# A change to a kernel

A Trainium2 kernel in raw Bass. Each change is traced through the code before it is run; then its result is given, and at the end why.

## The inputs

From the reference program:

~~~python
kernel_name = 'mk_adj_resnorm_d2_adj_r2_625ab3'
~~~

The reference program's inputs, by name, type and shape:

~~~text
x: float32 [8, 1024, 256]
adj: float32 [8, 1024, 1024]
L0_gnn_W1: float32 [512, 256]
L0_gnn_b1: float32 [512]
L0_gnn_gamma: float32 [512]
L0_gnn_beta: float32 [512]
L0_gnn_W2: float32 [256, 512]
L0_gnn_b2: float32 [256]
L1_gnn_W: float32 [256, 512]
~~~

## The kernel

This version passes the check below. Parts that the changes do not touch are left out, as marked.

~~~python
from contextlib import ExitStack
import concourse.bass as bass
from concourse import mybir
F32 = mybir.dt.float32
F32R = mybir.dt.float32r
BF16 = mybir.dt.bfloat16
ALU = mybir.AluOpType
ACT = mybir.ActivationFunctionType
P = 128
NORM_EPS = 1e-5
DEG_EPS = 1e-6
TINY = 1.1754944e-38
PRODUCT_BANKS = {
    "S1": (0, 1, 2, 3, 4, 5, 7, 6),
    "S2": (2, 3, 4, 5),
    "P": (0, 6, 2, 0, 6, 4, 2, 0),
    "M": (1, 7, 3, 1, 7, 5, 3, 1),
    "Q": (6, 7, 4, 5, 6, 7, 4, 5),
    "S3": (0, 1, 2, 3, 4, 5, 0, 1),
    "S4": (2, 3, 4, 5, 0, 1, 2, 3),
    "V": (4, 0, 2, 4, 0, 2, 4, 0),
    "VM": (5, 1, 3, 5, 1, 3, 5, 1),
    "L": (2, 3, 4, 5, 0, 1, 2, 3),
}
SPLIT = 4096.0
ROUND_DOWN = 1.0 - 0.5 / SPLIT
TRANSPOSE_BANKS = (6, 7)
N_BANKS = 8
Q_FIRST = 5
ROW_BANKS = (0, 1)
ROW_BEHIND = 0
T_SLOTS = 3
FIRST_DN_AT = (4, 6)
X1_SLOTS = 3
H_EARLY = 5
X1_IN_H = 6
DN_IN_Q = {5: (0,), 6: (1,)}
DN_BEFORE = {4: (4,), 5: (5,), 7: (6,)}
def graph_net(nc, x, adj, W1, b1, gamma, beta, W2, b2, WL, out):
    B, C, D = x.shape
    DH = W1.shape[0]
    NT = C // P
    ND = D // P
    NH = DH // P
    CH = 512
    NCH = C // CH
    assert NCH == 2 and NT == 8 and ND == 2 and NH == 4
    Q = 32
    NB = P // Q
    RB = C // NB
    assert RB == Q * NT
    DP = D + 2
    YP = 2 * D + 1
    NJ = NCH * NH
    NSQ = NCH * (NH - 1)
    BETWEEN = {1: ("gamma",), NT - 3: ("W1", "W1"), NT - 2: ("W2", "W2"), NT - 1: ("WL", "WL")}
    N_SIDE = TRANSPOSE_BANKS[0]
    set_of = {}
    def add_set(name, part):
        tb = TRANSPOSE_BANKS[0 if name == "bW2" else len(set_of) % 2]
        set_of[name, part] = tb, sum(other == tb for other, _ in set_of.values())
# ... lines 62 to 71 left out
    IN_B = 16 * NB
# ... lines 73 to 76 left out
    def add_job(stage, tile):
        if stage in PRODUCT_BANKS:
            bank = PRODUCT_BANKS[stage][tile]
        else:
            bank = TRANSPOSE_BANKS[turn[0] % 2]
            turn[0] += 1
        bank_of[stage, tile] = bank
        nth[stage, tile] = fills[bank]
        fills[bank] += 1
    for e in range(NT):
        add_job("S1", e)
    for j in range(NCH * ND):
        add_job("S2", j)
# ... lines 90 to 94 left out
    for stage in ("S3", "S4"):
        for e in range(NT):
            add_job(stage, e)
    for i in range(NT + 1):
        if i < NT:
            add_job("TX", i)
        if i > 0:
            add_job("V", i - 1)
            add_job("VM", i - 1)
    for i in range(NT):
        add_job("L", i)
    ctx = ExitStack()
    with ctx:
        at = [(nc.sbuf_base + 63) // 64 * 64]
        def place(name, shape, dt, offset=None):
            n = 4 if dt != BF16 else 2
            for d in shape[1:]:
                n *= d
            if offset is None:
                offset = at[0]
                at[0] += (n + 63) // 64 * 64
            return nc.alloc_sbuf_tensor_at(name, shape, dt, offset=offset), offset, offset + (n + 63) // 64 * 64
        raw, raw_at, _ = place("raw", [P, NT, C], F32)
        H, H_at, _ = place("H", [P, NT, C], F32R)
        adjT, _, _ = place("adjT", [P, NT, C], F32)
        HT, HT_at, _ = place("HT", [P, NT, C], F32R)
        x_hi, _, _ = place("x_hi", [P, NT, DP], F32R)
        x_lo, x_lo_at, _ = place("x_lo", [P, NT, D], F32R)
        m_hi, m_hi_at, _ = place("m_hi", [P, NT, D], F32R)
        m_lo, m_lo_at, _ = place("m_lo", [P, NT, D], F32R)
        x_in, _, _ = place("x_in", [P, NT, D], F32)
        xres, xres_at, _ = place("xres", [P, NT, D], F32)
        w_row, _, _ = place("w_row", [P, C], F32)
        W1_high, _, _ = place("W1_high", [P, ND, DH], F32R)
        W1_low, _, _ = place("W1_low", [P, ND, DH], F32R)
        W1_cross, _, _ = place("W1_cross", [P, ND, DH], F32R)
        gW2T, _, _ = place("gW2T", [P, NH, D + 1], F32)
        WLT, _, _ = place("WLT", [P, ND, 2 * D], F32)
        ssum_0, _, _ = place("ssum_0", [P, CH], F32)
        b2_row, _, _ = place("b2_row", [P, D], F32)
        bW2_row, _, _ = place("bW2_row", [P, D], F32)
        q_f32, q_at, _ = place("q_f32", [P, 2, D], F32)
        ident, _, _ = place("ident", [P, P], F32)
        small, _, _ = place("small", [P, 24, NT], F32)
        z_high, _, nxt = place("z_high", [P, ND, C], F32R, raw_at)
        z_f32, _, _ = place("z_f32", [P, ND, C], F32, nxt)
        z_low, _, nxt = place("z_low", [P, ND, C], F32R, nxt)
        z_cross, _, nxt = place("z_cross", [P, ND, C], F32R, nxt)
        hpre, hpre_at, nxt = place("hpre", [P, T_SLOTS, CH], F32, nxt)
        ssum_1, _, nxt = place("ssum_1", [P, CH], F32, nxt)
        ssum = (ssum_0, ssum_1)
        hT, _, _ = place("hT", [P, NH, C], F32, m_hi_at)
        assert nxt <= raw_at + 4 * NT * C
        adjB, _, _ = place("adjB", [P, NT, NB, RB], F32, raw_at)
        diagonals, _, nxt = place("diagonals", [P, NT, P], F32, raw_at)
        ones, _, _ = place("ones", [P, P], F32, nxt)
        yv, _, nxt = place("yv", [P, NT, YP], F32, HT_at)
        o_f32, _, nxt = place("o_f32", [P, 2, D], F32, nxt)
        unread_Q, _, _ = place("unread_Q", [P, C], BF16, hpre_at + 4 * CH * (T_SLOTS - 1))
        unread, _, _ = place("unread", [P, C], BF16, q_at)
        WL_high, _, nxt = place("WL_high", [P, ND, 2 * D], F32R, x_lo_at)
        WL_low, _, nxt = place("WL_low", [P, ND, 2 * D], F32R, nxt)
        assert nxt <= x_lo_at + 4 * NT * D
        WL_cross = [x_hi[:, 2 * d:2 * d + 2, 0:D] for d in range(ND)]
        x1_high = [x_hi[:, 2 * ND + n, 0:D] for n in range(X1_SLOTS)]
        x1_low, _, nxt = place("x1_low", [P, X1_SLOTS, D], F32R, H_at + 4 * C * X1_IN_H)
        x1_cross, _, nxt = place("x1_cross", [P, X1_SLOTS, D], F32R, nxt)
        assert nxt <= H_at + 4 * C * NT and 2 * ND + X1_SLOTS <= NT
        W1n, _, nxt = place("W1n", [P, NH, D], F32, m_hi_at)
        W2n, _, nxt = place("W2n", [P, ND, DH], F32, nxt)
        WLn, _, nxt = place("WLn", [P, ND, 2 * D], F32, nxt)
        beta_row, _, nxt = place("beta_row", [P, DH], F32, nxt)
        bW2_wide, _, nxt = place("bW2_wide", [P, ND, P], F32, nxt)
        gamma_n, _, nxt = place("gamma_n", [P, P], F32, nxt)
        mean_n, _, nxt = place("mean_n", [P, P], F32, nxt)
        assert nxt <= m_lo_at + 4 * NT * D and m_lo_at == m_hi_at + 4 * NT * D
        W2_mean, W2_sum = ssum_0[:, 0:D], ssum_0[:, D:2 * D]
        W1T, _, _ = place("W1T", [P, ND, DH], F32, xres_at)
        def col(n):
            return small[:, n, :]
        (dn, dn_pos, dn_safe, dn_inv, rDn, be_safe, rBe, deg_safe, rdeg, std_h, rstd_h, std_1, rstd_1,
         std_o, rstd_o, gb, shift_1, shift_o) = (col(n) for n in (*range(16), 18, 19))
        gamma_c, b1_c, bW2_c, eps_c = gb[:, 0:NH], gb[:, NH:2 * NH], small[:, 20, 0:ND], small[:, 16, 0:1]
        zero_c = small[:, 23, 0:1]
        stats, _, _ = place("stats", [P, NT, 6], F32)
        mv, _, _ = place("mv", [P, 3, NT, 2], F32)
        assert NT >= 2 * NH and at[0] <= nc.sbuf_usable_end, (at[0], nc.sbuf_usable_end)
        psum = ctx.enter_context(nc.psum_tensor("bank", [P, N_BANKS, 512], F32))
        banks = [psum[:, n, :] for n in range(N_BANKS)]
        def sem(name):
            return ctx.enter_context(nc.semaphore(name))
        bank_full = [sem(f"bank_full{n}") for n in range(N_BANKS)]
        bank_empty = [sem(f"bank_empty{n}") for n in range(N_BANKS)]
        raw_loaded = [sem(f"raw_loaded{n}") for n in range(NT // 2)]
        adjB_loaded = [sem(f"adjB_loaded{n}") for n in range(NT)]
        first_rows_loaded = [sem(f"first_rows_loaded{n}") for n in range(NT)]
        first_x_loaded = [sem(f"first_x_loaded{n}") for n in range(NT // 2)]
        adjT_ready, first_x_hi = (sem(n) for n in ("adjT_ready", "first_x_hi"))
        x_loaded, w_loaded, W2_loaded, W1_loaded, WL_loaded, gamma_loaded, beta_loaded, bias_loaded, table_loaded = (
            sem(n) for n in ("x_loaded", "w_loaded", "W2_loaded", "W1_loaded", "WL_loaded",
                              "gamma_loaded", "beta_loaded", "bias_loaded",
                              "table_loaded"))
        row_stored, row_loaded = sem("row_stored"), sem("row_loaded")
        ones_set, diagonals_done, row_full = sem("ones_set"), sem("diagonals_done"), sem("row_full")
        first_row_done = sem("first_row_done")
        rDn_dram = nc.dram_tensor("rDn_row", [C], F32)
        ident_zero, ident_ready, zero_ready, eps_ready, ones_ready, x_split, x_hi_done, xb_part, xb_ready = (
            sem(n) for n in ("ident_zero", "ident_ready", "zero_ready", "eps_ready", "ones_ready", "x_split", "x_hi_done",
                             "xb_part", "xb_ready"))
        q_hi_done, q_split, y_ones = (sem(n) for n in ("q_hi_done", "q_split", "y_ones"))
        H_ready, HT_ready, dn_ready, rDn_part, rDn_ready = (
            sem(n) for n in ("H_ready", "HT_ready", "dn_ready", "rDn_part", "rDn_ready"))
        be_done, rBe_ready, m_hi_done = (sem(n) for n in ("be_done", "rBe_ready", "m_hi_done"))
        relu_done, squared, squares_summed, msq_done = (
            sem(n) for n in ("relu_done", "squared", "squares_summed", "msq_done"))
# ... lines 210 to 229 left out
        def bank(stage, tile):
            return banks[bank_of[stage, tile]]
        def full(stage, tile, b):
            n = bank_of[stage, tile]
            return bank_full[n], b * fills[n] + (setup_fills[n] + nth[stage, tile] + 1)
        def emptied(stage, tile, b):
            n = bank_of[stage, tile]
            return bank_empty[n], b * fills[n] + (setup_empties[n] + nth[stage, tile] + 1)
        def free(stage, tile, b):
            n = bank_of[stage, tile]
            return bank_empty[n], b * fills[n] + (setup_empties[n] + nth[stage, tile])
        def set_full(name, part):
            tb, turn = set_of[name, part]
            return bank_full[tb], turn + 1
        def set_empty(name, part):
            tb, turn = set_of[name, part]
            return bank_empty[tb], turn + 1
        def set_bank(name, part):
            return banks[set_of[name, part][0]]
        def fills_bank(ins, stage, tile):
            ins.then_inc(bank_full[bank_of[stage, tile]], 1)
        def empties_bank(ins, stage, tile):
            ins.then_inc(bank_empty[bank_of[stage, tile]], 1)
        def over_graphs(eng, graph):
            with eng.Fori(0, B - 1) as b:
                graph(b, True)
            graph(B - 1, False)
        def store_run(queue, t, a):
            n = a * RB + t * Q
            queue.dma_start(out[B - 1, n:n + Q, :], xres[a * Q:(a + 1) * Q, t, :]).then_inc(out_stored, 16)
        block = ctx.enter_context(nc.Block())
        @block.sync
        def _(sp):
            def load_graph(b):
                for j in range(NT // 2):
                    if j == 0:
                        sp.wait_ge(*full("M", NJ - 1, b - 1))
                    elif j == NT // 2 - 1:
                        sp.wait_ge(*full("Q", NT - 1, b - 1))
                        sp.wait_ge(dn_ready, b * NT + len(DN_IN_Q))
                    for a in range(NB):
                        sp.dma_start(raw[a * Q:(a + 1) * Q, 2 * j:2 * j + 2, :],
                                     adj[b, a * RB + 2 * j * Q:a * RB + (2 * j + 2) * Q, :]
                                     .rearrange("(t r) e -> r t e", r=Q)).then_inc(raw_loaded[j], 16)
            def load_first_rows(t):
                sp.dma_start(raw[:, t, :], adj[0, t * P:(t + 1) * P, :]).then_inc(first_rows_loaded[t], 16)
            def load_first_x(j):
                sp.dma_start(x_in[:, 2 * j:2 * j + 2, :],
                             x[0, 2 * j * P:(2 * j + 2) * P, :].rearrange("(t p) d -> p t d", p=P))\
                  .then_inc(first_x_loaded[j], 16)
            def load_adjB(b, t):
                rows = adj[b, :, :].rearrange("(k t r) e -> t r k e", k=NB, t=NT)
                for a in range(NB):
                    sp.dma_start(adjB[a * Q:(a + 1) * Q, t, :, :], rows[t, :, :, a * RB:(a + 1) * RB])\
                      .then_inc(adjB_loaded[t], 16)
            def load_x(b):
                for a in range(NB):
                    sp.dma_start(x_in[a * Q:(a + 1) * Q, :, :],
                                 x[b, a * RB:(a + 1) * RB, :].rearrange("(t r) d -> r t d", r=Q)).then_inc(x_loaded, 16)
            def load_w(b):
                sp.dma_start(w_row[:, :], adj[b, 0, :].partition_broadcast(P)).then_inc(w_loaded, 16)
# ... lines 291 to 342 left out
        def _(pool):
            nc.gpsimd.memset(ident[:, :], 0.0).then_inc(ident_zero, 1)
            nc.gpsimd.memset(x_hi[:, :, D:DP].bitcast(F32), 1.0).then_inc(ones_ready, 1)
            nc.gpsimd.memset(eps_c, NORM_EPS).then_inc(eps_ready, 1)
            nc.gpsimd.memset(zero_c, 0.0).then_inc(zero_ready, 1)
# ... lines 348 to 350 left out
            pool.wait_ge(ident_zero, 1)
            nc.gpsimd.affine_select(out=ident[:, :], in_=ident[:, :], compare_op=ALU.not_equal, fill=1.0,
                                    base=0, pattern=[[-1, P]], channel_multiplier=1).then_inc(ident_ready, 1)
            def split_x(b):
                pool.wait_ge(x_hi_done, b)
                for t in range(NT):
                    nc.gpsimd.tensor_tensor(x_lo[:, t, :], x_in[:, t, :], x_hi[:, t, 0:D].bitcast(F32), ALU.subtract)\
                      .then_inc(x_split, 1)
            pool.wait_ge(W2T_scaled, NH // 2)
            for part in range(NH // 2):
                pool.wait_ge(*set_empty("W2", part))
            for k in range(1, NH):
                if k > 1:
                    pool.wait_ge(W2_summed, k - 1)
                nc.gpsimd.tensor_tensor(W2_sum, gW2T[:, 0, 0:D] if k == 1 else W2_sum, gW2T[:, k, 0:D], ALU.add)\
                  .then_inc(W2_summed, 1)
            pool.wait_ge(W2_mean_done, 1)
# ... lines 368 to 370 left out
            def residual(b):
                for t in range(NT):
                    nc.gpsimd.tensor_tensor(xres[:, t, :], x_in[:, t, :], x_in[:, t, :], ALU.add).then_inc(xb_part, 1)
                add_b2(b)
            def add_b2(b):
                for t in range(NT):
                    pool.wait_ge(xb_part, b * NT + t + 1)
                    nc.gpsimd.tensor_tensor(xres[:, t, :], xres[:, t, :], b2_row[:, :], ALU.add).then_inc(xb_ready, 1)
            def shift_of(norm, which, rstd, shift, scaled, done, i, b):
                pool.wait_ge(rstd_done[norm], b * NT + i + 1)
                nc.gpsimd.tensor_tensor(shift[:, i:i + 1], mv[:, which, i, 0:1], rstd[:, i:i + 1], ALU.mult)                  .then_inc(scaled, 1)
                pool.wait_ge(scaled, b * NT + i + 1)
                nc.gpsimd.tensor_tensor(shift[:, i:i + 1], zero_c, shift[:, i:i + 1], ALU.subtract).then_inc(done, 1)
            def graph(b, more, first=False):
# ... lines 385 to 390 left out
                for j in range(NJ):
                    if j % NH > 0:
                        pool.wait_ge(squared, b * NJ + j + 1)
                        if j % NH > 1:
                            pool.wait_ge(squares_summed, b * NSQ + j // NH * (NH - 1) + j % NH - 1)
                        nc.gpsimd.tensor_tensor(ssum[j // NH][:, :], ssum[j // NH][:, :], hpre[:, j % T_SLOTS, :], ALU.add)\
                          .then_inc(squares_summed, 1)
                for i in range(NT):
                    pool.wait_ge(q_hi_done, b * NT + i + 1)
                    nc.gpsimd.tensor_tensor(x_lo[:, i, :], q_f32[:, i % 2, :], x_hi[:, i, 0:D].bitcast(F32),
                                            ALU.subtract).then_inc(q_split, 1)
                if first:
# ... lines 403 to 414 left out
                def take_x1_cross(i):
                    pool.wait_ge(*emptied("TX", i, b))
                    n = i % X1_SLOTS
                    nc.gpsimd.tensor_tensor(x1_cross[:, n, :], x1_high[n].bitcast(F32),
                                            x1_low[:, n, :].bitcast(F32), ALU.subtract).then_inc(x1_cross_done, 1)
# ... lines 420 to 437 left out
        def _(act):
# ... lines 439 to 444 left out
            def split_x_hi(b):
                act.wait_ge(x_loaded, b * IN_B)
                nc.scalar.activation(x_hi[:, :, 0:D], x_in[:, :, :], ACT.Copy).then_inc(x_hi_done, 1)
            def split_first_x_hi(j):
                act.wait_ge(first_x_loaded[j], 16)
                nc.scalar.activation(x_hi[:, 2 * j:2 * j + 2, 0:D], x_in[:, 2 * j:2 * j + 2, :], ACT.Copy)\
                  .then_inc(first_x_hi, 1)
            def take_weight(name, part, target):
                act.wait_ge(*set_full(name, part))
                nc.scalar.activation(target, set_bank(name, part)[:, :], ACT.Copy)\
                  .then_inc(bank_empty[set_of[name, part][0]], 1)
            def scale_W2(part):
                act.wait_ge(*set_empty("gamma", 0))
                act.wait_ge(*set_full("W2", part))
                k = 2 * part
                nc.scalar.activation(gW2T[:, k, 0:D], set_bank("W2", part)[:, 0:D], ACT.Copy,
                                     scale=gamma_c[:, k:k + 1]).then_inc(W2T_scaled, 1)
                nc.scalar.activation(gW2T[:, k + 1, 0:D], set_bank("W2", part)[:, D:2 * D], ACT.Copy,
                                     scale=gamma_c[:, k + 1:k + 2]).then_inc(bank_empty[set_of["W2", part][0]], 1)
            def take_m_hi(stage, e, b, n):
                act.wait_ge(*full(stage, e, b))
                act.wait_ge(rBe_ready, b * NT + (e + 1 if stage == "S1" else NT))
                nc.scalar.activation(m_hi[:, e, :], bank(stage, e)[:, 0:D], ACT.Identity, scale=rBe[:, e:e + 1])\
                  .then_inc(m_hi_done, 1)
            def root(norm, which, std, i, b):
                act.wait_ge(var_done[norm], b * NT + i + 1)
                nc.scalar.activation(std[:, i:i + 1], mv[:, which, i, 1:2], ACT.Sqrt, bias=eps_c)\
                  .then_inc(std_done[norm], 1)
            def take_adjT(c, half):
                act.wait_ge(*set_full("adj", (c, half)))
                nc.scalar.activation(adjT[:, half * 4:half * 4 + 4, c * P:(c + 1) * P],
                                     set_bank("adj", (c, half))[:, :].rearrange("p (k c) -> p k c", c=P), ACT.Copy)\
                  .then_inc(bank_empty[set_of["adj", (c, half)][0]], 1)
            def take_set(name, part):
                if name == "W1":
                    take_weight("W1", part, W1T[:, part, :])
                elif name == "WL":
                    take_weight("WL", part, WLT[:, part, :])
                elif name == "W2":
                    scale_W2(part)
                else:
                    act.wait_ge(*set_full("gamma", 0))
                    nc.scalar.activation(gb, set_bank("gamma", 0)[:, 0:2 * NH], ACT.Copy)\
                      .then_inc(bank_empty[set_of["gamma", 0][0]], 1)
# ... lines 489 to 498 left out
            for e in range(NT):
                take_m_hi("S1", e, 0, e)
                if e == N_SIDE - 1:
                    for d in range(ND):
# ... lines 503 to 512 left out
            def store_rDn(b):
                act.wait_ge(rDn_ready, b + 1)
                act.wait_ge(row_loaded, b * 16)
                act.dma_start(rDn_dram.rearrange("(t p) -> p t", p=P), rDn, allow_slow_non_contiguous=True).then_inc(row_stored, 16)
            def load_rDn_row(b):
                act.wait_ge(row_stored, b * 16)
                act.dma_start(w_row[:, :], rDn_dram[:].partition_broadcast(P)).then_inc(row_loaded, 16)
# ... lines 520 to 523 left out
            def graph(b, more):
                def take_z_high(ch, d):
                    cols = slice(ch * CH, (ch + 1) * CH)
                    act.wait_ge(*emptied("S2", ch * ND + d, b))
                    nc.scalar.activation(z_high[:, d, cols], z_f32[:, d, cols], ACT.Copy,
                                         scale=ROUND_DOWN).then_inc(z_high_done, 1)
                    nc.scalar.activation(z_cross[:, d, cols], z_f32[:, d, cols], ACT.Copy,
                                         scale=SPLIT * ROUND_DOWN).then_inc(z_high_scaled, 1)
                def add_b1(j):
                    act.wait_ge(*full("P", j, b))
                    if j >= T_SLOTS and (j - T_SLOTS) % NH > 0:
                        act.wait_ge(squares_summed, b * NSQ + (j - T_SLOTS) // NH * (NH - 1) + (j - T_SLOTS) % NH)
                    elif j >= T_SLOTS:
                        act.wait_ge(relu_done, b * NJ + j - T_SLOTS + 1)
                    empties_bank(nc.scalar.activation(hpre[:, j % T_SLOTS, :], bank("P", j)[:, :], ACT.Identity,
                                                      scale=1.0 + 1.0 / SPLIT, bias=b1_c[:, j % NH:j % NH + 1]), "P", j)
                def take_relu(j):
                    act.wait_ge(*emptied("M", j, b))
                    nc.scalar.activation(hT[:, j % NH, j // NH * CH:(j // NH + 1) * CH], hpre[:, j % T_SLOTS, :], ACT.Relu)\
                      .then_inc(relu_done, 1)
                def square_mean(i):
                    act.wait_ge(*full("Q", i, b))
                    nc.scalar.activation(mv[:, 0, i, 0:1], bank("Q", i)[:, D:D + 1], ACT.Square).then_inc(msq_done, 1)
                def take_x_hi(i):
                    act.wait_ge(*emptied("Q", i, b))
                    nc.scalar.activation(x_hi[:, i, 0:D], q_f32[:, i % 2, :], ACT.Copy).then_inc(q_hi_done, 1)
                act.wait_ge(HT_ready, b * NT + NT)
                act.wait_ge(dn_ready, b * NT + NT)
                for d in range(ND):
# ... lines 553 to 574 left out
                def centre_rows(norm, rstd, shift, done, i):
                    act.wait_ge(done, b * NT + i + 1)
                    nc.scalar.activation(xres[:, i, :], xres[:, i, :], ACT.Identity,
                                         scale=rstd[:, i:i + 1], bias=shift[:, i:i + 1]).then_inc(normed[norm], 1)
                def take_x1(i):
                    n = i % X1_SLOTS
                    act.wait_ge(*full("TX", i, b))
                    nc.scalar.activation(x1_high[n], bank("TX", i)[:, 0:D], ACT.Copy, scale=ROUND_DOWN)\
                      .then_inc(x1_high_done, 1)
                    nc.scalar.activation(x1_cross[:, n, :], bank("TX", i)[:, 0:D], ACT.Copy, scale=SPLIT * ROUND_DOWN)\
                      .then_inc(x1_scaled, 1)
# ... lines 586 to 591 left out
                for i in range(NT):
# ... lines 593 to 596 left out
                    if i == 1:
                        centre_rows("1", rstd_1, shift_1, shift_1_done, NT - 1)
                    act.wait_ge(*full("V", i, b))
                    empties_bank(nc.scalar.activation(yv[:, i, 0:2 * D], bank("V", i)[:, :], ACT.Copy,
                                                      scale=1.0 + 1.0 / SPLIT), "V", i)
                if more:
                    act.wait_ge(*full("VM", NT - 1, b))
                    split_x_hi(b + 1)
                    load_rDn_row(b + 1)
# ... lines 606 to 619 left out
                if more:
                    for e in range(NT):
                        take_m_hi("S1", e, b + 1, e)
            over_graphs(act, graph)
        @block.vector
        def _(dve):
            def build_first_H(c):
                dve.wait_ge(first_rows_loaded[c], 16)
                nc.vector.tensor_scalar(H[:, c, :], raw[:, c, :], 0.0, None, ALU.not_equal).then_inc(H_ready, 1)
            def build_H_tile(c, b):
                dve.wait_ge(raw_loaded[c // 2], b * IN_B)
                nc.vector.tensor_scalar(H[:, c, :].rearrange("p (t k r) -> p t k r", t=NT, k=NB),
                                        raw[:, c, :].rearrange("p (k t r) -> p t k r", k=NB, t=NT), 0.0, None,
                                        ALU.not_equal).then_inc(H_ready, 1)
            def sum_Dn(c, b, into, loaded):
                dve.wait_ge(*loaded)
                if c == 0:
                    dve.wait_ge(w_loaded, b * 16 + 16)
                else:
                    dve.wait_ge(dn_ready, b * NT + c)
                nc.vector.scalar_tensor_tensor(out=into[:, :], in0=raw[:, c, :], scalar=0.0, in1=w_row[:, :],
                                               op0=ALU.not_equal, op1=ALU.mult,
                                               accum_out=dn[:, c:c + 1]).then_inc(dn_ready, 1)
            def build_rDn(b):
                dve.wait_ge(dn_ready, b * NT + NT)
                nc.vector.tensor_scalar(dn_pos, dn, 0.0, None, ALU.is_gt).then_inc(rDn_part, 1)
                nc.vector.tensor_scalar(dn_safe, dn, TINY, None, ALU.max).then_inc(rDn_part, 1)
                dve.wait_ge(rDn_part, b * 3 + 2)
                nc.vector.reciprocal(dn_inv, dn_safe).then_inc(rDn_part, 1)
                dve.wait_ge(rDn_part, b * 3 + 3)
                nc.vector.tensor_tensor(rDn, dn_inv, dn_pos, ALU.mult).then_inc(rDn_ready, 1)
            def inverse_root(norm, std, rstd, i, b):
                dve.wait_ge(std_done[norm], b * NT + i + 1)
                nc.vector.reciprocal(rstd[:, i:i + 1], std[:, i:i + 1]).then_inc(rstd_done[norm], 1)
            def centre(norm, which, rows, rstd, i, b):
                dve.wait_ge(rstd_done[norm], b * NT + i + 1)
                nc.vector.tensor_scalar(rows, rows, mv[:, which, i, 0:1], rstd[:, i:i + 1],
                                        ALU.subtract, ALU.mult).then_inc(normed[norm], 1)
            def moments(norm, which, src, i, b):
                nc.vector.bn_stats(stats[:, i, :], src)
                dve.drain()
                nc.vector.bn_aggr(mv[:, which, i, :], stats[:, i, :]).then_inc(var_done[norm], 1)
            def take_m_lo(stage, e, b, n):
                dve.wait_ge(m_hi_done, b * (2 * NT) + (n + 1))
                empties_bank(nc.vector.scalar_tensor_tensor(
                    out=m_lo[:, e, :], in0=bank(stage, e)[:, 0:D], scalar=rBe[:, e:e + 1],
                    in1=m_hi[:, e, :].bitcast(F32), op0=ALU.mult, op1=ALU.subtract), stage, e)
            def build_HT_columns(c):
                for half in range(2):
                    dve.wait_ge(*set_empty("adj", (c, half)))
                nc.vector.tensor_scalar(HT[:, :, c * P:(c + 1) * P], adjT[:, :, c * P:(c + 1) * P], 0.0, None,
                                        ALU.not_equal).then_inc(HT_ready, 1)
            def transpose_blocks(t, b):
                dve.wait_ge(adjB_loaded[t], (b - 1) * (16 * NB) + 16 * NB)
                nc.vector.transpose(adjT[:, :, t * P:(t + 1) * P],
                                    adjB[:, t, :, :].rearrange("p k (j c) -> p j k c", c=Q)).then_inc(adjT_ready, 1)
            def build_HT_rows(k, b):
                dve.wait_ge(adjT_ready, (b - 1) * NT + NT)
                nc.vector.tensor_scalar(HT[:, k, :], adjT[:, k, :], 0.0, None, ALU.not_equal).then_inc(HT_ready, 1)
            for n in range(N_SIDE):
                nc.vector.memset(banks[n][:, 0:1], 0.0).then_inc(bank_empty[n], 1)
            def sum_bW2():
                dve.wait_ge(W2_loaded, 16)
                dve.wait_ge(beta_loaded, 16)
                dve.wait_ge(dn_ready, 3)
                for o in range(ND):
                    if o > 0:
                        dve.wait_ge(bW2_summed, o)
                    nc.vector.scalar_tensor_tensor(out=unread[:, 0:DH], in0=W2n[:, o, :], scalar=1.0,
                                                   in1=beta_row[:, :], op0=ALU.mult, op1=ALU.mult,
                                                   accum_out=bW2_c[:, o:o + 1]).then_inc(bW2_summed, 1)
                for o in range(ND):
                    dve.wait_ge(bW2_summed, o + 1)
                    nc.vector.tensor_copy(bW2_wide[:, o, :], bW2_c[:, o:o + 1].to_broadcast([P, P]))\
                      .then_inc(bW2_wide_done, 1)
            def take_rBe(e, b):
                dve.wait_ge(*full("S1", e, b))
                nc.vector.tensor_scalar(be_safe[:, e:e + 1], bank("S1", e)[:, D:D + 1], 1.0, None, ALU.max)\
                  .then_inc(be_done, 1)
                dve.wait_ge(be_done, b * NT + e + 1)
                nc.vector.reciprocal(rBe[:, e:e + 1], be_safe[:, e:e + 1]).then_inc(rBe_ready, 1)
            def take_first_rBe():
                for e in range(N_SIDE):
                    dve.wait_ge(*full("S1", e, 0))
                nc.vector.tensor_scalar(be_safe[:, 0:N_SIDE], psum[:, 0:N_SIDE, D:D + 1].rearrange("p e c -> p (e c)"),
                                        1.0, None, ALU.max).then_inc(be_done, N_SIDE)
                dve.wait_ge(be_done, N_SIDE)
                nc.vector.reciprocal(rBe[:, 0:N_SIDE], be_safe[:, 0:N_SIDE]).then_inc(rBe_ready, N_SIDE)
            def take_W1_low(d):
                dve.wait_ge(W1_high_done, d + 1)
                nc.vector.tensor_tensor(W1_low[:, d, :], W1T[:, d, :], W1_high[:, d, :].bitcast(F32),
                                        ALU.subtract).then_inc(W1_low_done, 1)
            def take_W1_cross(d):
                dve.wait_ge(W1_low_done, d + 1)
                nc.vector.scalar_tensor_tensor(out=W1_cross[:, d, :], in0=W1_low[:, d, :].bitcast(F32), scalar=-SPLIT,
                                               in1=W1_high[:, d, :].bitcast(F32), op0=ALU.mult, op1=ALU.add)\
                  .then_inc(W1_cross_done, 1)
            def split_first_x_lo(tiles):
                for t in tiles:
                    nc.vector.tensor_tensor(x_lo[:, t, :], x_in[:, t, :], x_hi[:, t, 0:D].bitcast(F32), ALU.subtract)\
                      .then_inc(x_split, 1)
            for c in range(NT):
                build_first_H(c)
                if c % 2 == 0:
                    dve.wait_ge(first_x_hi, c // 2 + 1)
                    split_first_x_lo((c, c + 1))
                if c >= 2:
                    build_HT_columns(c - 2)
                if c in FIRST_DN_AT:
                    sum_Dn(FIRST_DN_AT.index(c), 0, unread, (first_rows_loaded[FIRST_DN_AT.index(c)], 16))
            sum_Dn(2, 0, unread, (first_rows_loaded[2], 16))
            sum_bW2()
            for t in (3, 4):
                sum_Dn(t, 0, unread, (first_rows_loaded[t], 16))
            take_first_rBe()
            take_m_lo("S1", 0, 0, 0)
            build_HT_columns(NT - 2)
            take_m_lo("S1", 1, 0, 1)
            build_HT_columns(NT - 1)
            for e in range(2, N_SIDE):
                take_m_lo("S1", e, 0, e)
            sum_Dn(5, 0, unread, (first_rows_loaded[5], 16))
            for e in range(N_SIDE, NT):
                take_rBe(e, 0)
                sum_Dn(e, 0, unread, (first_rows_loaded[e], 16))
                take_m_lo("S1", e, 0, e)
            build_rDn(0)
            nc.vector.memset(ones[:, :], 1.0).then_inc(ones_set, 1)
            dve.wait_ge(rDn_ready, 1)
            dve.wait_ge(ident_ready, 1)
            nc.vector.tensor_tensor(diagonals[:, :, :], ident[:, :].unsqueeze(1).to_broadcast([P, NT, P]),
                                    rDn.unsqueeze(2).to_broadcast([P, NT, P]), ALU.mult).then_inc(diagonals_done, 1)
            for d in range(ND):
                take_W1_low(d)
            for d in range(ND):
                take_W1_cross(d)
            def graph(b, more):
                dve.wait_ge(rDn_ready, b + 1)
                def scale_z(ch, d):
                    cols = slice(ch * CH, (ch + 1) * CH)
                    dve.wait_ge(*full("S2", ch * ND + d, b))
                    dve.wait_ge(row_loaded, b * 16 + 16)
                    if ch > 0:
                        dve.wait_ge(first_row_done, 1)
                    empties_bank(nc.vector.tensor_tensor(z_f32[:, d, cols], bank("S2", ch * ND + d)[:, :],
                                                         w_row[:, cols], ALU.mult), "S2", ch * ND + d)
                def take_z_low(ch, d):
                    cols = slice(ch * CH, (ch + 1) * CH)
                    dve.wait_ge(z_high_scaled, b * (NCH * ND) + ch * ND + d + 1)
                    nc.vector.scalar_tensor_tensor(
                        out=z_low[:, d, cols], in0=z_f32[:, d, cols], scalar=SPLIT,
                        in1=z_cross[:, d, cols].bitcast(F32), op0=ALU.mult, op1=ALU.subtract).then_inc(z_low_done, 1)
                def subtract_cross(j):
                    dve.wait_ge(*full("M", j, b))
                    dve.wait_ge(*emptied("P", j, b))
                    empties_bank(nc.vector.scalar_tensor_tensor(
                        out=hpre[:, j % T_SLOTS, :], in0=bank("M", j)[:, :], scalar=-1.0 / SPLIT,
                        in1=hpre[:, j % T_SLOTS, :], op0=ALU.mult, op1=ALU.add), "M", j)
                def square(j):
                    f, ch = j % NH, j // NH
                    h = hT[:, f, ch * CH:(ch + 1) * CH]
                    dve.wait_ge(relu_done, b * NJ + j + 1)
                    if j == 0:
                        dve.wait_ge(W2_centred, NH)
                    nc.vector.tensor_tensor(hpre[:, j % T_SLOTS, :] if f > 0 else ssum[ch][:, :], h, h, ALU.mult)\
                      .then_inc(squared, 1)
                def take_q(i):
                    dve.wait_ge(msq_done, b * NT + i + 1)
                    nc.vector.scalar_tensor_tensor(out=mv[:, 0, i, 1:2], in0=bank("Q", i)[:, D + 1:D + 2],
                                                   scalar=mv[:, 0, i, 0:1], in1=mv[:, 0, i, 0:1],
                                                   op0=ALU.max, op1=ALU.subtract).then_inc(var_done["h"], 1)
                    inverse_root("h", std_h, rstd_h, i, b)
                    dve.wait_ge(rstd_done["h"], b * NT + i + 1)
                    if i >= 2:
                        dve.wait_ge(q_split, b * NT + i - 1)
                    empties_bank(nc.vector.scalar_tensor_tensor(
                        out=q_f32[:, i % 2, :], in0=bank("Q", i)[:, 0:D], scalar=rstd_h[:, i:i + 1],
                        in1=bW2_row[:, :], op0=ALU.mult, op1=ALU.add), "Q", i)
                for d in range(ND):
                    scale_z(0, d)
# ... lines 800 to 810 left out
                def next_Dn(tiles, into):
                    if more:
                        for c in tiles:
                            sum_Dn(c, b + 1, into, (raw_loaded[c // 2], (b + 1) * IN_B))
# ... lines 815 to 827 left out
                def take_x1_low(i):
                    n = i % X1_SLOTS
                    dve.wait_ge(x1_scaled, b * NT + i + 1)
                    empties_bank(nc.vector.scalar_tensor_tensor(
                        out=x1_low[:, n, :], in0=bank("TX", i)[:, 0:D], scalar=SPLIT,
                        in1=x1_cross[:, n, :].bitcast(F32), op0=ALU.mult, op1=ALU.subtract), "TX", i)
                dve.wait_ge(xb_ready, b * NT + NT)
                for i in range(NT + 1):
                    if i in (NT - 2, NT - 1):
                        take_x1_low(i - (NT - 2))
                    if i < NT:
                        dve.wait_ge(*full("S4", i, b))
                        empties_bank(nc.vector.scalar_tensor_tensor(
                            out=xres[:, i, :], in0=bank("S4", i)[:, 0:D], scalar=rDn[:, i:i + 1],
                            in1=xres[:, i, :], op0=ALU.mult, op1=ALU.add), "S4", i)
                    if i > 0:
                        inverse_root("1", std_1, rstd_1, i - 1, b)
# ... lines 845 to 858 left out
                for i in range(NT):
                    dve.wait_ge(*full("VM", i, b))
                    dve.wait_ge(*emptied("V", i, b))
                    empties_bank(nc.vector.tensor_tensor(yv[:, i, 0:2 * D], yv[:, i, 0:2 * D], bank("VM", i)[:, :],
# ... lines 863 to 868 left out
                for i in range(NT + 1):
                    if i < NT:
                        dve.wait_ge(*full("L", i, b))
                        nc.vector.tensor_scalar(deg_safe[:, i:i + 1], bank("L", i)[:, D:D + 1], DEG_EPS, None,
                                                ALU.max).then_inc(deg_done, 1)
                    if i > 0:
                        inverse_root("o", std_o, rstd_o, i - 1, b)
                    if i < NT:
                        dve.wait_ge(deg_done, b * NT + i + 1)
                        nc.vector.reciprocal(rdeg[:, i:i + 1], deg_safe[:, i:i + 1]).then_inc(rdeg_done, 1)
                    if not more and i > 0:
                        centre("o", 2, xres[:, i - 1, :], rstd_o, i - 1, b)
                    if i < NT:
                        dve.wait_ge(rdeg_done, b * NT + i + 1)
                        empties_bank(nc.vector.scalar_tensor_tensor(
                            out=o_f32[:, i % 2, :], in0=bank("L", i)[:, 0:D], scalar=rdeg[:, i:i + 1],
                            in1=yv[:, i, 0:D], op0=ALU.mult, op1=ALU.add), "L", i)
                        dve.wait_ge(*emptied("L", i, b))
                        nc.vector.scalar_tensor_tensor(out=xres[:, i, :], in0=o_f32[:, i % 2, :], scalar=0.0,
                                                       in1=xres[:, i, :], op0=ALU.max, op1=ALU.add)\
                          .then_inc(sum_done, 1)
                        dve.wait_ge(sum_done, b * NT + i + 1)
                        moments("o", 2, xres[:, i, :], i, b)
                        if more:
                            transpose_blocks(i, b + 1)
                if more:
                    for e in range(NT):
                        build_HT_rows(e, b + 1)
                        if e >= 1:
                            take_rBe(e - 1, b + 1)
                            take_m_lo("S1", e - 1, b + 1, e - 1)
                    take_rBe(NT - 1, b + 1)
                    take_m_lo("S1", NT - 1, b + 1, NT - 1)
            over_graphs(dve, graph)
        @block.tensor
        def _(pe):
            mm = nc.tensor.matmul
            pe.wait_ge(ident_ready, 1)
            def transpose_four(name, part, four):
                tb, turn = set_of[name, part]
                if turn > 0:
                    pe.wait_ge(bank_empty[tb], turn)
                for j, src in enumerate(four):
                    last = nc.tensor.transpose(banks[tb][:, j * P:(j + 1) * P], src, ident[:, :])
                last.then_inc(bank_full[tb], 1)
            def tiled(stage, b, n_cols, ready, parts, operands, group=2, behind_k=None, before_last=None):
                def one(i, k):
                    for part in range(parts):
                        lhsT, rhs = operands(k, i, part)
                        last = mm(bank(stage, i)[:, 0:n_cols], lhsT, rhs, start=(k == 0 and part == 0),
                                  stop=(k == NT - 1 and part == parts - 1))
                    if k == NT - 1:
                        fills_bank(last, stage, i)
                for k in range(NT):
                    ready(k)
                    for i in range(group):
                        if k == 0:
                            pe.wait_ge(*free(stage, i, b))
                        one(i, k)
                    if behind_k:
                        behind_k(k)
                for i in range(group, NT):
                    if i == NT - 2 and before_last:
                        before_last()
                    pe.wait_ge(*free(stage, i, b))
                    for k in range(NT):
                        one(i, k)
            def H_columns(c, e):
                return H[:, c, e * P:(e + 1) * P]
            def s1_step(e, c, b):
                lhsT = H_columns(c, e)
                hi = (bank("S1", e)[:, 0:DP], lhsT, x_hi[:, c, :])
                lo = (bank("S1", e)[:, 0:D], lhsT, x_lo[:, c, :])
                for n, args in enumerate((hi, lo) if c < NT - 1 else (lo, hi)):
                    last = mm(*args, start=(c == 0 and n == 0), stop=(c == NT - 1 and n == 1))
                if c == NT - 1:
                    fills_bank(last, "S1", e)
            def transpose_adj(c, half):
                transpose_four("adj", (c, half), [raw[:, c, k * P:(k + 1) * P] for k in range(4 * half, 4 * half + 4)])
            def transpose_set(name, part):
                if name == "W1":
                    pe.wait_ge(W1_loaded, 16)
                    transpose_four("W1", part, [W1n[:, h, part * P:(part + 1) * P] for h in range(NH)])
                elif name == "WL":
                    pe.wait_ge(WL_loaded, 16)
                    transpose_four("WL", part, [WLn[:, o, (side * ND + part) * P:(side * ND + part + 1) * P]
                                                for side in range(2) for o in range(ND)])
                elif name == "W2":
                    pe.wait_ge(W2_loaded, 16)
                    transpose_four("W2", part, [W2n[:, o, k * P:(k + 1) * P]
                                                for k in (2 * part, 2 * part + 1) for o in range(ND)])
                elif name == "gamma":
                    pe.wait_ge(gamma_loaded, 32)
                    tb, turn = set_of["gamma", 0]
                    pe.wait_ge(bank_empty[tb], turn)
                    nc.tensor.transpose(banks[tb][:, 0:2 * NH], gamma_n[0:2 * NH, :], ident[0:2 * NH, 0:2 * NH])\
                      .then_inc(bank_full[tb], 1)
                else:
                    pe.wait_ge(bW2_wide_done, ND)
                    pe.wait_ge(mean_ready, 1)
                    pe.wait_ge(W2_summed, NH - 1)
                    tb, turn = set_of["bW2", 0]
                    pe.wait_ge(bank_empty[tb], turn)
                    mm(banks[tb][:, D:2 * D], mean_n[:, :], W2_sum, start=True, stop=True)
                    for o in range(ND):
                        last = nc.tensor.transpose(banks[tb][:, o * P:(o + 1) * P], bW2_wide[:, o, :], ident[:, :])
                    last.then_inc(bank_full[tb], 1)
            pe.wait_ge(ones_ready, 1)
            for c in range(NT):
                pe.wait_ge(first_rows_loaded[c], 16)
                transpose_adj(c, 0)
                if c == 0:
                    transpose_adj(c, 1)
                pe.wait_ge(H_ready, c + 1)
                pe.wait_ge(x_split, c + 1)
                for e in range(N_SIDE):
                    if c == 0:
                        pe.wait_ge(*free("S1", e, 0))
                    if e == 2 and c in BETWEEN:
                        transpose_set(BETWEEN[c][0], 0)
                    if e == 3 and c > 0:
                        transpose_adj(c, 1)
                    if e == 5 and len(BETWEEN.get(c, ())) > 1:
                        transpose_set(BETWEEN[c][1], 1)
                    s1_step(e, c, 0)
            for e in range(N_SIDE, NT):
                pe.wait_ge(*free("S1", e, 0))
                for c in range(NT):
                    if e == N_SIDE and c == NT - 3:
                        transpose_set("bW2", 0)
                    s1_step(e, c, 0)
            def make_row():
                pe.wait_ge(ones_set, 1)
                pe.wait_ge(diagonals_done, 1)
                for ch in range(NCH):
                    pe.wait_ge(*emptied("S1", ROW_BANKS[ch], 0))
                    mm(banks[ROW_BANKS[ch]][:, :], ones[:, :], diagonals[:, ch * 4:ch * 4 + 4, :],
                       start=True, stop=True).then_inc(row_full, 1)
            def graph(b, more, first=False):
                def s2_step(ch, k):
                    for d in range(ND):
                        job = ch * ND + d
                        if k == 0:
                            pe.wait_ge(*free("S2", job, b))
                        for n, m in enumerate((m_hi, m_lo)):
                            last = mm(bank("S2", job)[:, :], m[:, k, d * P:(d + 1) * P],
                                      HT[:, k, ch * CH:(ch + 1) * CH], start=(k == 0 and n == 0),
                                      stop=(k == NT - 1 and n == 1))
                        if k == NT - 1:
                            fills_bank(last, "S2", job)
                for k in range(NT):
                    pe.wait_ge(HT_ready, b * NT + max(NT // NCH, k + 1))
                    pe.wait_ge(*emptied("S1", k, b))
                    s2_step(0, k)
                pe.wait_ge(HT_ready, b * NT + NT)
                for k in range(NT):
                    s2_step(1, k)
# ... lines 1026 to 1062 left out
                def last_of_Q(c):
                    if Q_FIRST + c < NT:
                        take_product_Q(Q_FIRST + c)
                def transpose_x1(i):
                    pe.wait_ge(*free("TX", i, b))
                    pe.wait_ge(normed["1"], b * NT + i + 1)
                    for d in range(ND):
                        last = nc.tensor.transpose(bank("TX", i)[:, d * P:(d + 1) * P],
                                                   xres[:, i, d * P:(d + 1) * P], ident[:, :])
                    fills_bank(last, "TX", i)
                tiled("S3", b, D, lambda c: pe.wait_ge(q_split, b * NT + c + 1), 2,
                      lambda c, e, part: (H_columns(c, e), (x_hi, x_lo)[part][:, c, 0:D]),
                      group=4, behind_k=last_of_Q)
                tiled("S4", b, D, lambda e: pe.wait_ge(*emptied("S3", e, b)), 2,
                      lambda e, i, part: (HT[:, e, i * P:(i + 1) * P], (m_hi, m_lo)[part][:, e, :]),
                      before_last=lambda: (transpose_x1(0), transpose_x1(1)))
                transpose_x1(2)
# ... lines 1080 to 1099 left out
                tiled("L", b, D + 1, lambda j: pe.wait_ge(*emptied("VM", j, b)), 1,
                      lambda j, i, part: (adjT[:, j, i * P:(i + 1) * P], yv[:, j, D:YP]), group=1)
                if more:
                    pe.wait_ge(x_split, (b + 1) * NT + NT)
                    for e in range(NT):
                        pe.wait_ge(*free("S1", e, b + 1))
                        for c in range(NT):
                            if e == 0:
                                pe.wait_ge(H_ready, (b + 1) * NT + c + 1)
                            s1_step(e, c, b + 1)
            graph(0, True, True)
            with pe.Fori(1, B - 1) as b:
                graph(b, True)
            graph(B - 1, False)
_INS = ['x', 'adj', 'L0_gnn_W1', 'L0_gnn_b1', 'L0_gnn_gamma', 'L0_gnn_beta', 'L0_gnn_W2', 'L0_gnn_b2', 'L1_gnn_W']
def kernel(**inputs):
# ... lines 1116 to 1121 left out
    for name in _INS:
        a = _np.ascontiguousarray(inputs[name])
        arrays[f"in_{name}_dram"] = a
        args.append(nc.dram_tensor(f"in_{name}_dram", a.shape, _mybir.dt.from_np(a.dtype), kind="ExternalInput").ap())
    shape = inputs['x'].shape
    args.append(nc.dram_tensor("out_0_dram", shape, _mybir.dt.from_np(_np.dtype('float32')),
# ... lines 1128 to 1132 left out
~~~

## The check

Each version is built for the chip and then run in the instruction-level simulator with its race detector on. The run must end, and the outputs must be finite and agree with the reference within bounds. A version can fail by a data race, a semaphore race, a deadlock, NaN or inf, wrong values, a read of memory that it has not written, or a refusal by the build. The simulator fills memory that was never written with NaN and refuses most reads of bytes that still belong to an earlier tile.

## Change 1, to the kernel above

~~~diff
--- before.py
+++ after.py
@@ -176,6 +176,7 @@
          std_o, rstd_o, gb, shift_1, shift_o) = (col(n) for n in (*range(16), 18, 19))
         gamma_c, b1_c, bW2_c, eps_c = gb[:, 0:NH], gb[:, NH:2 * NH], small[:, 20, 0:ND], small[:, 16, 0:1]
         zero_c = small[:, 23, 0:1]
+        be_sum = col(21)
         stats, _, _ = place("stats", [P, NT, 6], F32)
         mv, _, _ = place("mv", [P, 3, NT, 2], F32)
         assert NT >= 2 * NH and at[0] <= nc.sbuf_usable_end, (at[0], nc.sbuf_usable_end)
@@ -675,7 +676,8 @@
                                     adjB[:, t, :, :].rearrange("p k (j c) -> p j k c", c=Q)).then_inc(adjT_ready, 1)
             def build_HT_rows(k, b):
                 dve.wait_ge(adjT_ready, (b - 1) * NT + NT)
-                nc.vector.tensor_scalar(HT[:, k, :], adjT[:, k, :], 0.0, None, ALU.not_equal).then_inc(HT_ready, 1)
+                nc.vector.tensor_scalar(HT[:, k, :], adjT[:, k, :], 0.0, None, ALU.not_equal, ALU.add,
+                                        accum_out=be_sum[:, k:k + 1]).then_inc(HT_ready, 1)
             for n in range(N_SIDE):
                 nc.vector.memset(banks[n][:, 0:1], 0.0).then_inc(bank_empty[n], 1)
             def sum_bW2():
@@ -692,10 +694,8 @@
                     dve.wait_ge(bW2_summed, o + 1)
                     nc.vector.tensor_copy(bW2_wide[:, o, :], bW2_c[:, o:o + 1].to_broadcast([P, P]))\
                       .then_inc(bW2_wide_done, 1)
-            def take_rBe(e, b):
-                dve.wait_ge(*full("S1", e, b))
-                nc.vector.tensor_scalar(be_safe[:, e:e + 1], bank("S1", e)[:, D:D + 1], 1.0, None, ALU.max)\
-                  .then_inc(be_done, 1)
+            def take_rBe(e, b, count):
+                nc.vector.tensor_scalar(be_safe[:, e:e + 1], count, 1.0, None, ALU.max).then_inc(be_done, 1)
                 dve.wait_ge(be_done, b * NT + e + 1)
                 nc.vector.reciprocal(rBe[:, e:e + 1], be_safe[:, e:e + 1]).then_inc(rBe_ready, 1)
             def take_first_rBe():
@@ -740,7 +740,8 @@
                 take_m_lo("S1", e, 0, e)
             sum_Dn(5, 0, unread, (first_rows_loaded[5], 16))
             for e in range(N_SIDE, NT):
-                take_rBe(e, 0)
+                dve.wait_ge(*full("S1", e, 0))
+                take_rBe(e, 0, bank("S1", e)[:, D:D + 1])
                 sum_Dn(e, 0, unread, (first_rows_loaded[e], 16))
                 take_m_lo("S1", e, 0, e)
             build_rDn(0)
@@ -894,10 +895,10 @@
                 if more:
                     for e in range(NT):
                         build_HT_rows(e, b + 1)
+                        dve.wait_ge(HT_ready, b * NT + NT + e + 1)
+                        take_rBe(e, b + 1, be_sum[:, e:e + 1])
                         if e >= 1:
-                            take_rBe(e - 1, b + 1)
                             take_m_lo("S1", e - 1, b + 1, e - 1)
-                    take_rBe(NT - 1, b + 1)
                     take_m_lo("S1", NT - 1, b + 1, NT - 1)
             over_graphs(dve, graph)
         @block.tensor
@@ -935,9 +936,9 @@
                         one(i, k)
             def H_columns(c, e):
                 return H[:, c, e * P:(e + 1) * P]
-            def s1_step(e, c, b):
+            def s1_step(e, c, b, columns=D):
                 lhsT = H_columns(c, e)
-                hi = (bank("S1", e)[:, 0:DP], lhsT, x_hi[:, c, :])
+                hi = (bank("S1", e)[:, 0:columns], lhsT, x_hi[:, c, 0:columns])
                 lo = (bank("S1", e)[:, 0:D], lhsT, x_lo[:, c, :])
                 for n, args in enumerate((hi, lo) if c < NT - 1 else (lo, hi)):
                     last = mm(*args, start=(c == 0 and n == 0), stop=(c == NT - 1 and n == 1))
@@ -990,13 +991,13 @@
                         transpose_adj(c, 1)
                     if e == 5 and len(BETWEEN.get(c, ())) > 1:
                         transpose_set(BETWEEN[c][1], 1)
-                    s1_step(e, c, 0)
+                    s1_step(e, c, 0, DP)
             for e in range(N_SIDE, NT):
                 pe.wait_ge(*free("S1", e, 0))
                 for c in range(NT):
                     if e == N_SIDE and c == NT - 3:
                         transpose_set("bW2", 0)
-                    s1_step(e, c, 0)
+                    s1_step(e, c, 0, DP)
             def make_row():
                 pe.wait_ge(ones_set, 1)
                 pe.wait_ge(diagonals_done, 1)
~~~

### Trace

1. The hunks in order.
 - `be_sum = col(21)`: a view `small[:, 21, :]`, [128, 8] fp32.
 - `build_HT_rows`: the `tensor_scalar` gains `ALU.add` and `accum_out=be_sum[:, k:k + 1]`; it still increments `HT_ready`.
 - `take_rBe(e, b, count)`: loses its `full("S1", e, b)` wait and takes its source as an argument; touches `be_safe`, `rBe`, `be_done`, `rBe_ready`.
 - First-graph loop e = 6, 7: the `full` wait moves to the caller, with the bank column as source.
 - Tail of the DVE graph: a wait on `HT_ready`, then `take_rBe(e, b + 1, be_sum[:, e:e + 1])` in the same trip.
 - `s1_step`: a `columns=D` parameter; the hi matmul covers `0:columns` of the S1 bank and of `x_hi`.
 - The two setup call sites pass `DP`; the call in the PE graph keeps the default 256.

2. Is slot 21 free? `small` is `[P, 24, NT]`. The name tuple takes 0 to 15, 18 and 19; `eps_c` is in 16, `bW2_c` in 20, `zero_c` in 23. Slots 17, 21 and 22 are not named in any printed line. Some lines are left out, and none of the printed ones reaches slot 21. No new space is placed, so the allocation total is unchanged.

3. Does the accumulator hold the right number? The old count was column D of S1: the sum over nodes of `H[c, e*P+p]` times the ones in `x_hi[:, :, D:DP]`. The new one sums `adjT[:, k, :] != 0` over all 1024 free elements. For b >= 1, `H` is permuted by `p (k t r) -> p t k r`, so hyperedge tile t at partition k*32+r is edge k*256+t*32+r. `transpose_blocks` reads `adjB[:, t]` as `p j k c`, with blocks of 32, so `adjT` tile j at partition a*32+c' corresponds to edge a*256+j*32+c' (the `a` rows of `load_adjB` take columns `a*RB:(a+1)*RB`, split `(j c)`). Same edge, same tile, same partition. The node order inside the sum does not matter. The values are 0 and 1, at most 1024 of them, exact in fp32.

4. Operand legality. The input and `HT` are SBUF, `accum_out` is an fp32 [128, 1] column. The Trainium skill's VectorE material names `tensor_scalar` with an accumulator output as an existing form. `op1=ALU.add` with no second scalar is read here as the reduction; the Trainium skill does not state the builder's argument meaning. If add instead took an absent scalar there would be a refusal, a residual risk only. `accum_out` already appears in `sum_Dn` on a different instruction, with the same fp32 destination kind.

5. Is `be_sum` read before it lands? The DVE's in-order pipe does not make a same-engine read of a fresh [P, 1] statistic safe, as the Trainium skill's VectorE page warns. The added line is `dve.wait_ge(HT_ready, b * NT + NT + e + 1)`. Setup runs `build_HT_columns` for c = 0..7, so `HT_ready` is 8. Graph 0, e = 0: the row build takes it to 9, and the wait asks 0+8+0+1 = 9. At e = 3: 12 and 12. At e = 7: 16 and 16. Graph 1, e = 0: 17, and 8+8+0+1 = 17. The threshold always names the latest increment, by the instruction whose accumulator is read. The same shape, `dn_ready` then `dn`, serves `sum_Dn` and `build_rDn`.

6. `be_safe` to `reciprocal`: setup makes `be_done` 6 by `take_first_rBe`, then 7 and 8. Graph 0, e = 0 raises it to 9; the wait is (b+1)*8+0+1 = 9. At e = 7 it is 16. These counts are unaffected by the move.

7. The removed `full("S1")` wait carried more than the count read: it also ordered the PE's bank writes before DVE. What now orders `take_m_lo`, which reads `bank("S1", e)[:, 0:D]`? It waits for `m_hi_done >= (b+1)*16 + e + 1`. ACT's `take_m_hi` waits `full("S1", e, b+1)` before the activation that increments it, so PE to ACT to DVE is a chain. It also keeps ACT's and DVE's reads of one bank apart. Before, DVE read the bank ahead of ACT; that read is now gone.

8. Could the earlier write of `rBe[:, e]` overtake an old reader? Graph b's second use is in `take_m_hi("S3", ...)`. Those complete before `m_lo` for S3, which empties the S3 banks; PE's S4 waits `emptied("S3", e, b)`, and DVE waits `full("S4", i, b)` far above the tail. So all ACT reads of the old `rBe` are ordered before the new write. The S3 loop on DVE is left out, but this printed chain closes it. DVE's own earlier reads, in the S3 `take_m_lo`, are ordered by the same chain.

9. `rBe_ready` can now run ahead of S1. ACT's S1 wait for e = 0 in graph 1 is 1*8+1 = 9, satisfied by the right reciprocal. ACT still has its own `full` wait first, so an early count releases nothing early. Reads of `rBe` in `take_m_lo` are behind `m_hi_done`, which is behind `rBe_ready`.

10. Can the new order deadlock? Trip e = 0: build row 0, own wait, `take_rBe(0)`. Trip 1: build row 1, `take_rBe(1)`, `take_m_lo` 0. That last one needs ACT, which needs S1 tile 0 from PE, which needs `H_ready`, `x_split` and a free bank, all produced earlier or elsewhere. PE's S1 does not wait for `HT_ready`. At e = 7, `take_rBe(7)` precedes `m_lo` 6, then `m_lo` 7. No circle appears; DVE waits strictly less than before.

11. The matmul change. Graph calls write `bank[:, 0:256]` from `x_hi[:, c, 0:256]`, shapes matching. The start flag stays on the hi matmul of c = 0 and covers all columns that lo touches; at c = 7 the order is (lo, hi), with stop and `fills_bank` on hi. Stale columns 256 and 257 in later graphs: readers are `take_first_rBe` and the e = 6, 7 calls, all in setup, where `DP` is passed. `take_m_hi` and `take_m_lo` stop at D.

12. Setup e = 6, 7: `dve.wait_ge(*full("S1", e, 0))` precedes the column read, so that read is as guarded as it was. No other caller of the three-argument `take_rBe` remains in old form in the printed lines.

13. Reuse of `be_sum` in the next graph: the writer and the only reader are both DVE, and a whole graph of waits lies between, including the `be_done` wait on the reading instruction. Nothing is outstanding.

14. Weighing: the riskiest new access is the DVE read of `be_sum[:, e:e + 1]`, closed by `dve.wait_ge(HT_ready, b * NT + NT + e + 1)`; the removed bank wait is replaced through `m_hi_done`. Left over are the unseen slot use and the argument form in step 4. The forecast is a pass.

Verdict before the run: it passes the check (chance of passing: 88 in 100).

### Result

The version passed the check. It also gave the right result on a Trainium2 chip.

## Why change 1 passed

A near version read memory that it had not written, or went out of bounds:

~~~text
RuntimeError: Attempt to read data for sbuf tensor HT_52 (id: 9) accessed memory that's potentially conflicting with
  - HT_f32_53 (line 116, 
~~~

From that version to this one:

~~~diff
--- before.py
+++ after.py
@@ -119,5 +119,4 @@
         adjT, _, _ = place("adjT", [P, NT, C], F32)
         HT, HT_at, _ = place("HT", [P, NT, C], F32R)
-        HT_f32, _, _ = place("HT_f32", [P, NT, C], F32, HT_at)
         x_hi, _, _ = place("x_hi", [P, NT, DP], F32R)
         x_lo, x_lo_at, _ = place("x_lo", [P, NT, D], F32R)
@@ -678,5 +677,5 @@
             def build_HT_rows(k, b):
                 dve.wait_ge(adjT_ready, (b - 1) * NT + NT)
-                nc.vector.tensor_scalar(HT_f32[:, k, :], adjT[:, k, :], 0.0, None, ALU.not_equal, ALU.add,
+                nc.vector.tensor_scalar(HT[:, k, :], adjT[:, k, :], 0.0, None, ALU.not_equal, ALU.add,
                                         accum_out=be_sum[:, k:k + 1]).then_inc(HT_ready, 1)
             for n in range(N_SIDE):
~~~

The rewritten line is where it could break most easily. In `build_HT_rows` the `tensor_scalar` now also sums, but its main output is still `HT[:, k, :]`, the name that PE's `s2_step` reads as `HT[:, k, ch * CH:(ch + 1) * CH]`. The near version wrote the same bytes as `HT_f32`, placed at `HT_at`. Its message names the pair: a read of `HT_52` met bytes conflicting with `HT_f32_53`. The reading instruction is not named; likely it is a PE matmul on `HT` after a graph tail. The deciding rule comes from the message and the stated check: the simulator tracks bytes by the tensor that last wrote them, so the writer and the reader must use one name. In the unchanged kernel that line wrote `HT` too. `yv`, also placed at `HT_at`, is followed by fresh `HT` writes before the next S2.

The other risks close in the code. `dve.wait_ge(HT_ready, b * NT + NT + e + 1)` asks 9 for graph 0's first row, exactly what its write raises, so `be_sum` has landed. The removed `full("S1", e, b)` wait survives through `take_m_hi` and `m_hi_done`. The near version on a chip: not run.

The trace in hindsight. The forecast was right. Steps 5 and 7 decided it: the new wait covers the accumulator column, and `m_hi_done` replaces the removed bank wait. Step 10 is false in "DVE waits strictly less than before": each tail tile loses one wait, on the S1 bank, and gains one, on `HT_ready`. The other counts recompute. The trace never asked under which name the rewritten line writes the `HT` bytes, shared with `yv`, so the near version's fault was not examined. Step 8 rested partly on left-out lines, the S3 calls of `take_m_hi` and `take_m_lo`; step 2's unseen slot uses were left out too. The pass settles step 4's doubt: the build takes `ALU.add` with `accum_out`, and the sums agree.

To carry over. When a rewritten instruction gains an accumulator output, check that its main output keeps the tensor name its readers use, and that a wait that covers that instruction, or on the same engine an explicit drain, stands before the accumulator column is read.
